# Graph layer, then top-2 routing over 16 expert feed-forwards, then normalisation

A Trainium2 kernel in raw Bass, and a series of changes to it. Each change is traced through the code, then its result is given.

The kernel runs in blocks in which each engine has its own program, and only semaphores order one engine or DMA queue against another. After the graph part, the second block normalises 6250 rows in 7 groups of 7 tiles, picks two experts per row, and scatters the rows into `xs` by indirect DMA. The expert block walks 114 tiles of 128 rows: sync loads and stores, tensor transposes and multiplies with the weights in `W`, and scalar and vector empty the banks of `PS`. Tiles alternate between two halves `u` of buffers such as `X3`, `H3`, `HT3` and `O3`. The last block gathers two expert rows per node from `ys`, weights and sums them with the normalised input and the expert bias, normalises again and stores 49 tiles.

## The inputs

The reference program's inputs, by name, type and shape:

~~~text
x: float32 [6250, 256]
src: int32 [106250]
dst: int32 [106250]
L0_gnn_W1: float32 [256, 64]
L0_gnn_b1: float32 [64]
L0_gnn_W2: float32 [64, 1024]
L0_gnn_b2: float32 [1024]
L0_ffn_gate_w: float32 [256, 16]
L0_ffn_gate_b: float32 [16]
L0_ffn_w1: float32 [16, 256, 512]
L0_ffn_b1: float32 [16, 512]
L0_ffn_w2: float32 [16, 512, 256]
L0_ffn_b2: float32 [16, 256]
L0_ffn_gamma: float32 [256]
L0_ffn_beta: float32 [256]
~~~

## The kernel

This version passes the check below. Parts that the changes do not touch are left out, as marked.

~~~python
import concourse.bass as bass
from concourse import mybir
from contextlib import ExitStack
P = 128
N, C = 6250, 256
EDGES = 106250
HID = 64
E, F = 16, 512
NT = -(-N // P)
LAST = N - (NT - 1) * P
EPS = 1e-5
EC = EDGES // P
ETAIL = EDGES - EC * P
GC = 32
NCH = 832
NG = NCH // GC
PAD_INDEX = 8191
LO_BITS = 7
BLK = -(-NCH // P)
GT = 7
NGT = NT // GT
CAP = 6400
MT = 114
XROWS = E * CAP
WCOLS = 2 * C * F // P
assert MT * P >= 2 * N + E * (P - 1) and MT % 2 == 0 and N + P <= CAP
assert NG * GC == NCH and NG % 2 == 0 and NGT * GT == NT and NGT % 2 == 1
def build(nc, x, src, dst, gW1, gb1, gW2, gb2, gate_w, gate_b, w1, b1, w2, b2, gamma, beta, out):
    fp32, bf16, fp16 = mybir.dt.float32, mybir.dt.bfloat16, mybir.dt.float16
    i32, u32 = mybir.dt.int32, mybir.dt.uint32
    ALU = mybir.AluOpType
    ACT = mybir.ActivationFunctionType
    AX = mybir.AxisListType
    ds = bass.ds
    ctx = ExitStack()
    with ctx:
        def sb(name, shape, dt):
            return ctx.enter_context(nc.sbuf_tensor(name, shape, dt))
        def sem(name):
            return ctx.enter_context(nc.semaphore(name))
        lo_rows = nc.dram_tensor("lo_rows", (NCH, P), bf16, kind="Internal").ap()
        xs = nc.dram_tensor("xs", (XROWS, C), fp32, kind="Internal").ap()
        ys = nc.dram_tensor("ys", (MT * P, C), fp32, kind="Internal").ap()
        W = sb("W", [P, E * WCOLS], fp32)
        XH = sb("XH", [P, NT, C], fp32)
        RB = 14336
        R = sb("R", [P, RB // 4], fp32)
# ... lines 48 to 67 left out
        EARLY = 4
        MIDDLE = 9
# ... lines 70 to 170 left out
        IDX = sb("IDX", [P, NT, 2], fp32)
        TOPV = sb("TOPV", [P, NT, 2], fp32)
        SLOT = sb("SLOT", [P, NT, 2], fp32)
        WT = sb("WT", [P, 2, NT], fp32)
# ... lines 175 to 187 left out
        et = sb("et", [P, 4], fp32)
        tile_e = sb("tile_e", [1, P], i32)
        tile_r = sb("tile_r", [1, P], i32)
        dbase = sb("dbase", [P, E], fp32)
        GM = sb("GM", [P, NT, E], fp32)
        SLOTI = sb("SLOTI", [P, NT, 2], i32)
        gidx = sb("gidx", [P, 4], i32)
        PS = ctx.enter_context(nc.psum_tensor("PS", [P, 8, 512], fp32))
        def wt1(e_col, k):
            return W[:, ds(e_col + k * F, F)]
        def wt2(e_col, j):
            return W[:, ds(e_col + 2 * F + j * C, C)]
        def load_expert(eng, e, done):
            eng.dma_start(W[:, e * WCOLS:e * WCOLS + 2 * F],
                          w1[e].rearrange("(p k) f -> p (k f)", k=2)).then_inc(done, 16)
            eng.dma_start(W[:, e * WCOLS + 2 * F:(e + 1) * WCOLS],
                          w2[e].rearrange("(p j) h -> p (j h)", j=4)).then_inc(done, 16)
        weights_in = sem("weights_in")
        late_in = [sem(f"late_in{e}") for e in range(MIDDLE, E)]
        experts_ready = sem("experts_ready")
        pool_mark = sem("pool_mark")
        def linker(eng, signal, start=0):
            state = [start, 0]
            def link(ins):
                state[1] += 1
                ins.then_inc(signal, 1)
                eng.wait_ge(signal, state[0] + state[1])
            def rebase(base):
                state[0], state[1] = base, 0
            link.rebase = rebase
            link.state = state
            return link
        def wait_past(eng, signal, count):
            if not isinstance(count, int) or count > 0:
                eng.wait_ge(signal, count)
        consts_set = sem("consts_set")
        pads_set = sem("pads_set")
# ... lines 225 to 264 left out
        N_CONSTS = 16
        with nc.Block() as block:
            @block.gpsimd
            def _(pool):
                pool.memset(XH[96:P, NT - 1, :], 0.0).then_inc(pads_set, 1)
                pool.wait_ge(pads_set, 1)
                pool.memset(dst_i[:, EC:NCH], PAD_INDEX).then_inc(pads_set, 1)
                pool.memset(src_i[:, EC:NCH], PAD_INDEX).then_inc(pads_set, 1)
                made = [0]
                def const(ins):
                    ins.then_inc(consts_set, 1)
                    made[0] += 1
                const(pool.iota(iota_lo, pattern=[[1, P], [0, GC]], base=0, channel_multiplier=0,
                                allow_small_or_imprecise_dtypes=True))
                const(pool.iota(iota_hi, pattern=[[1, NT], [0, GC]], base=0, channel_multiplier=0,
                                allow_small_or_imprecise_dtypes=True))
                const(pool.memset(ident[:, :], 0.0))
                const(pool.memset(identb[:, :], 0.0))
                const(pool.memset(upper[:, :], 1.0))
                const(pool.memset(onesb[:, :], 1.0))
                const(pool.memset(zerob[:, :], 0.0))
                const(pool.memset(rowmask[:, :], 1.0))
                const(pool.memset(cnt_in[:, :, :], 0.0))
                const(pool.iota(iota_p[:, :], pattern=[[0, 1]], base=0, channel_multiplier=1,
                                allow_small_or_imprecise_dtypes=True))
                const(pool.iota(iota16[:, :], pattern=[[1, E]], base=0, channel_multiplier=0,
                                allow_small_or_imprecise_dtypes=True))
                const(pool.iota(ecap[:, :], pattern=[[CAP, E]], base=0, channel_multiplier=0,
                                allow_small_or_imprecise_dtypes=True))
                pool.wait_ge(consts_set, made[0])
                for m in (ident, identb):
                    const(pool.affine_select(out=m[:, :], in_=m[:, :], compare_op=ALU.not_equal, fill=1.0,
                                             base=0, pattern=[[-1, P]], channel_multiplier=1))
                const(pool.affine_select(out=upper[:, :], in_=upper[:, :], compare_op=ALU.is_gt, fill=0.0,
                                         base=0, pattern=[[1, P]], channel_multiplier=-1))
                const(pool.affine_select(out=rowmask[:, :], in_=rowmask[:, :], compare_op=ALU.is_gt, fill=0.0,
                                         base=LAST, pattern=[[0, 1]], channel_multiplier=-1))
                assert made[0] == N_CONSTS
            @block.sync
            def _(sp):
                sp.wait_ge(pads_set, 3)
                for a, b in ((dst, dst_i), (src, src_i)):
                    sp.dma_start(b[:, 0:EC], a[0:EC * P].rearrange("(p c) -> p c", p=P)).then_inc(idx_in, 16)
                    sp.dma_start(b[0:ETAIL, EC:EC + 1],
                                 a[EC * P:EDGES].rearrange("(p c) -> p c", p=ETAIL)).then_inc(idx_in, 16)
                sp.dma_start(XH[:, 0:NT - 1, :],
                             x[0:(NT - 1) * P, :].rearrange("(t p) c -> p t c", p=P)).then_inc(x_loaded, 16)
                sp.dma_start(XH[0:LAST, NT - 1, :], x[(NT - 1) * P:N, :]).then_inc(x_loaded, 16)
                for e in range(EARLY):
                    load_expert(sp, e, weights_in)
                sp.wait_ge(loT_copied, 2)
                sp.dma_start(lo_rows[0:(BLK - 1) * P, :].rearrange("(b q) m -> q b m", q=P),
                             loT[:, 0:BLK - 1, :]).then_inc(lo_stored, 16)
                sp.dma_start(lo_rows[(BLK - 1) * P:NCH, :],
                             loT[0:NCH - (BLK - 1) * P, BLK - 1, :]).then_inc(lo_stored, 16)
                sp.wait_ge(lo_stored, 32)
                def load_lo(g, u):
                    sp.dma_start(lo_bc[:, u, :],
                                 lo_rows[ds(g * GC, GC), :].rearrange("c m -> (c m)").partition_broadcast(P)
                                 ).then_inc(lo_bc_in[u], 16)
                sp.wait_ge(idx_split, 4)
                load_lo(0, 0)
                load_lo(1, 1)
                with sp.Fori(1, NG // 2) as i:
                    for u in range(2):
                        sp.wait_ge(oht_ready, 2 * i + (u - 1))
                        load_lo(2 * i + u, u)
                sp.wait_ge(src_free, NG + 2)
                sp.dma_start(gW2_sb[0:HID, :], gW2).then_inc(gb2_in, 16)
                sp.dma_start(gb2_bc, gb2.partition_broadcast(P)).then_inc(gb2_in, 16)
# ... lines 335 to 379 left out
            def _(pe):
# ... lines 381 to 401 left out
                HC = GC // 2
# ... lines 403 to 444 left out
            def _(dve):
# ... lines 446 to 456 left out
                def onehot(into, part, values, g, size):
                    return nc.vector.tensor_tensor(into, part[:, ds(g * GC, GC)].unsqueeze(1)
                                                   .to_broadcast([P, size, GC]), values, ALU.is_equal)
# ... lines 460 to 484 left out
                PER = 2 * 12
# ... lines 486 to 520 left out
                HALF = NG // 4
# ... lines 522 to 575 left out
        e_ready = sem("e_ready")
        def pairs(eng, body):
            for u in range(2):
                body(u, 0, u, False)
            with eng.Fori(1, NGT // 2) as i:
                for u in range(2):
                    body(2 * i + u, i, u, False)
            body(NGT - 1, NGT // 2, 0, True)
        with nc.Block() as block:
            @block.sync
            def _(sp):
                for e in range(EARLY, MIDDLE):
                    load_expert(sp, e, weights_in)
                def load_x(g, i, u, last):
                    sp.wait_ge(xin_free, g + 1)
                    head = (GT - 1) * P
                    rows = LAST if last else P
                    sp.dma_start(x_in[:, u, 0:GT - 1, :],
                                 x[ds(g * (GT * P), head), :].rearrange("(t p) c -> p t c", p=P)
                                 ).then_inc(xin_in[u], 16)
                    sp.dma_start(x_in[0:rows, u, GT - 1, :], x[ds(g * (GT * P) + head, rows), :]
                                 ).then_inc(xin_in[u], 16)
                pairs(sp, load_x)
                sp.wait_ge(pads_ready, 1)
                sp.wait_ge(zrows_set, 1)
                with sp.Fori(0, E) as e:
                    row = sp.value_load(pad_i[0:1, ds(e, 1)], min_val=0, max_val=XROWS - P)
                    sp.dma_start(xs[ds(row, P), :], zrows).then_inc(pads_in, 16)
                sp.wait_ge(pads_in, 16 * E)
            @block.gpsimd
            def _(pool):
                def send(g, i, u, last):
                    pool.wait_ge(slots_ready, g + 1)
                    pool.sem_inc(pool_mark, 1)
                    for j in range(GT):
                        rows = LAST if last and j == GT - 1 else P
                        for k in range(2):
                            nc.gpsimd.indirect_dma_start(
                                out=xs[:, :], out_offset=bass.IndirectOffsetOnAxis(ap=slot_i[0:rows, u, j, k:k + 1], axis=0),
                                in_=xn[0:rows, u, j, :], in_offset=None).then_inc(xn_sent[u], 16)
                nc.gpsimd.memset(zrows, 0.0).then_inc(zrows_set, 1)
                pairs(pool, send)
            @block.scalar
            def _(act):
                def normalise(g, i, u, last):
                    act.wait_ge(var2, g + 1)
                    act.activation(sd[:, ds(g * GT, GT)], tmpa[:, ds(g * GT, GT)], ACT.Sqrt).then_inc(sd2, 1)
                    act.wait_ge(norm2, g + 1)
                    wait_past(act, xn_sent[u], (16 * 2 * GT) * i)
                    for j in range(GT):
                        row = XH[:, ds(g * GT + j, 1), :].rearrange("p o c -> p (o c)")
                        nc.scalar.activation(xn[:, u, j, :], row, ACT.Identity, bias=nmr[:, ds(g * GT + j, 1)],
                                             scale=rstd[:, ds(g * GT + j, 1)]).then_inc(xn_ready, 1)
                    wait_past(act, logits_done, g + 0)
                    for b in range(4):
                        n = 2 if b < 3 else 1
                        act.wait_ge(turned2, 4 * g + (b + 1))
                        act.activation(xnT[:, 2 * b:2 * b + n], PS[:, b, 0:n * C].rearrange("p (j k m) -> p j k m", j=n, k=2),
                                       ACT.Copy).then_inc(turned2_read, 1)
                pairs(act, normalise)
                act.wait_ge(prefixed, NGT)
                for u in range(2):
                    act.wait_ge(xn_sent[u], 16 * 2 * GT * (NGT - NGT // 2 if u == 0 else NGT // 2))
                for e in range(MIDDLE, E):
                    load_expert(act, e, late_in[e - MIDDLE])
                act.wait_ge(d_ready, 1)
                act.activation(sd[:, :], tmpa[:, :], ACT.Exp).then_inc(e_ready, 1)
            @block.tensor
            def _(pe):
                def gate(g, i, u, last):
                    for b in range(4):
                        n = 2 if b < 3 else 1
                        pe.wait_ge(xn_ready, GT * g + (2 * b + n))
                        wait_past(pe, turned2_read, 4 * g + 0)
                        for j in range(n):
                            for k in range(2):
                                last_ins = nc.tensor.transpose(
                                    PS[:, b, j * C + k * P:j * C + (k + 1) * P],
                                    xn[:, u, 2 * b + j, :].rearrange("p (c k) -> p k c", k=2)[:, k, :], ident[:, :])
                        last_ins.then_inc(turned2, 1)
                    pe.wait_ge(turned2_read, 4 * g + 4)
                    wait_past(pe, logits_read, g + 0)
                    for j in range(GT):
                        for k in range(2):
                            last_ins = nc.tensor.matmul(PS[:, 4, j * E:(j + 1) * E], xnT[:, j, k, :], gw_sb[:, k, :],
                                                        start=(k == 0), stop=(k == 1))
                    last_ins.then_inc(logits_done, 1)
                    pe.wait_ge(counted, g + 1)
                    s = cnt_in[:, :, :].rearrange("p j e -> p (j e)")
                    nc.tensor.matmul(PS[:, 5, 0:(GT + 1) * E], upper[:, :], s, start=True, stop=False)
                    for j in range(GT):
                        o = PS[:, 5, (j + 1) * E:(GT + 1) * E].rearrange("p (j e) -> p j e", e=E)
                        last_ins = nc.tensor.matmul(o, onesb[:, :], cnt_in[:, j:j + 1, :].to_broadcast([P, GT - j, E]),
                                                    start=False, stop=(j == GT - 1))
                    last_ins.then_inc(prefixed, 1)
                pairs(pe, gate)
                pe.wait_ge(tab_ready, 1)
                nc.tensor.transpose(PS[0:1, 6, 0:P], et[:, 0:1], ident[:, :])
                nc.tensor.transpose(PS[0:1, 6, P:2 * P], et[:, 1:2], ident[:, :]).then_inc(tab_turned, 1)
            @block.vector
            def _(dve):
# ... lines 677 to 679 left out
                A_STEPS, B_STEPS = 6 + 2, 3 + 1 + 2 + 2 + 4
# ... lines 681 to 701 left out
                def scale(g):
                    dve.wait_ge(sd2, g + 1)
                    nc.vector.reciprocal(rstd[:, ds(g * GT, GT)], sd[:, ds(g * GT, GT)]).then_inc(rstd2, 1)
                    dve.wait_ge(rstd2, g + 1)
                    nc.vector.scalar_tensor_tensor(nmr[:, ds(g * GT, GT)],
                                                   mv2[:, :, 0], -1.0,
                                                   rstd[:, ds(g * GT, GT)], ALU.mult, ALU.mult).then_inc(norm2, 1)
                def route(g, i, u, last=False):
                    dve.wait_ge(logits_done, g + 1)
                    link(nc.vector.tensor_tensor(logit[:, :, :], PS[:, 4, 0:GT * E].rearrange("p (j e) -> p j e", e=E),
                                                 gateb_bc[:, :].unsqueeze(1).to_broadcast([P, GT, E]), ALU.add))
                    dve.sem_inc(logits_read, 1)
                    for j in range(GT):
                        ins = nc.vector.max(top[:, j, :], logit[:, j, :])
                    link(ins)
                    nc.vector.tensor_scalar(TOPV[:, ds(g * GT, GT), :], top[:, :, 0:2], 1.0, None, ALU.mult)
                    for j in range(GT):
                        ins = nc.vector.max_index(topi[:, j, :], top[:, j, :], logit[:, j, :])
                    link(ins)
                    link(nc.vector.tensor_scalar(IDX[:, ds(g * GT, GT), :], topi[:, :, 0:2], 1.0, None, ALU.mult))
                    for k in range(2):
                        link(nc.vector.tensor_tensor(
                            oh[:, k], iota16[:, :].unsqueeze(1).to_broadcast([P, GT, E]),
                            IDX[:, ds(g * GT, GT), k:k + 1].to_broadcast([P, GT, E]), ALU.is_equal))
                    if last:
                        for k in range(2):
                            nc.vector.tensor_scalar(oh[:, k, GT - 1, :], oh[:, k, GT - 1, :], rowmask[:, :], None,
                                                    ALU.mult).then_inc(masked, 1)
                        dve.wait_ge(masked, 2)
                    nc.vector.tensor_tensor(cnt_in[:, 0:GT, :], oh[:, 0], oh[:, 1], ALU.add).then_inc(counted, 1)
                    dve.wait_ge(prefixed, g + 1)
                    link(nc.vector.tensor_tensor(posq[:, :, :], PS[:, 5, 0:GT * E].rearrange("p (j e) -> p j e", e=E),
                                                 carry[:, :].unsqueeze(1).to_broadcast([P, GT, E]), ALU.add))
                    link(nc.vector.tensor_tensor(carry[:, :], PS[:, 5, GT * E:(GT + 1) * E], carry[:, :], ALU.add))
                    for k in range(2):
                        link(nc.vector.tensor_tensor(prodq[:, :, :], oh[:, k], posq[:, :, :], ALU.mult))
                        link(nc.vector.tensor_reduce(SLOT[:, ds(g * GT, GT), k:k + 1].rearrange("p t o -> p (t o)"),
                                                     prodq[:, :, :], AX.X, ALU.add))
                    wait_past(dve, xn_sent[u], (16 * 2 * GT) * i)
                    nc.vector.tensor_scalar(slot_i[:, u], SLOT[:, ds(g * GT, GT), :], 1.0, None, ALU.mult).then_inc(slots_ready, 1)
                affine(0, 0, 0)
                scale(0)
                start = link.state[1]
                def pair(i):
                    link.rebase(i * (2 * (A_STEPS + B_STEPS)) + start)
                    affine(2 * i + 1, i, 1)
                    route(2 * i, i, 0)
                    scale(2 * i + 1)
                    affine(2 * i + 2, i + 1, 0)
                    route(2 * i + 1, i, 1)
                    scale(2 * i + 2)
                    assert link.state[1] == 2 * (A_STEPS + B_STEPS), link.state
                pair(0)
                with dve.Fori(1, NGT // 2) as i:
                    pair(i)
                link.rebase(start + (NGT // 2) * 2 * (A_STEPS + B_STEPS))
                route(NGT - 1, NGT // 2, 0, True)
                nc.vector.tensor_copy(pad_i[:, :], carry[0:1, :]).then_inc(pads_ready, 1)
                link(nc.vector.tensor_tensor(p16[:, :], carry[:, :], ecap[:, :], ALU.subtract))
                link(nc.vector.tensor_scalar(p16[:, :], p16[:, :], float(P - 1), None, ALU.add))
                link(nc.vector.tensor_copy(cnti[:, :], p16[:, :]))
# ... lines 763 to 780 left out
                dve.wait_ge(tab_turned, 1)
                link(nc.vector.tensor_copy(tile_e[:, :], PS[0:1, 6, 0:P]))
                link(nc.vector.tensor_copy(tile_r[:, :], PS[0:1, 6, P:2 * P]))
                link(nc.vector.tensor_tensor(dbase[:, :], cum[:, cur, :], nt16[:, :], ALU.subtract))
# ... lines 785 to 792 left out
        x3_in = [sem("x3_in0"), sem("x3_in1")]
        x_turned = sem("x_turned")
        xt_copied = sem("xt_copied")
        mm1_done = sem("mm1_done")
        h_copied = sem("h_copied")
        h_turned = sem("h_turned")
        relu_act = sem("relu_act")
        relu_dve = sem("relu_dve")
        mm2_done = sem("mm2_done")
        o_copied = sem("o_copied")
        o_sent = [sem("o_sent0"), sem("o_sent1")]
        pool3 = sem("pool3")
        with nc.Block() as block:
            def odd_even(eng, body):
                body(1, 1, 0)
                body(2, 0, 1)
                with eng.Fori(1, (MT - 2) // 2) as i:
                    body(2 * i + 1, 1, i)
                    body(2 * i + 2, 0, i + 1)
            @block.sync
            def _(sp):
                def load(t, u):
                    row = sp.value_load(tile_r[0:1, ds(t, 1)], min_val=0, max_val=XROWS - P)
                    sp.dma_start(X3[:, u, :], xs[ds(row, P), :]).then_inc(x3_in[u], 16)
                def store(t, u):
                    sp.wait_ge(o_copied, t + 3)
                    sp.dma_start(ys[ds(t * P, P), :], O3[:, u, :]).then_inc(o_sent[u], 16)
                load(0, 0)
                load(1, 1)
                sp.wait_ge(x_turned, 1)
                load(2, 0)
                sp.wait_ge(x_turned, 2)
                load(3, 1)
                store(0, 0)
                with sp.Fori(1, MT // 2 - 1) as i:
                    for u in range(2):
                        sp.wait_ge(x_turned, 2 * i + (u + 1))
                        load(2 * i + (u + 2), u)
                        store(2 * i + (u - 1), 1 - u)
                store(MT - 3, 1)
                store(MT - 2, 0)
                store(MT - 1, 1)
                for u in range(2):
                    sp.wait_ge(o_sent[u], 16 * (MT // 2))
            @block.tensor
            def _(pe):
                def turn_x(t, u, half):
                    pe.wait_ge(x3_in[u], 16 * half + 16)
                    cols = X3[:, u, :].rearrange("p (c k) -> p k c", k=2)
                    for k in range(2):
                        last = nc.tensor.transpose(PS[:, u, k * P:(k + 1) * P], cols[:, k, :], ident[:, :])
                    last.then_inc(x_turned, 1)
                def up(t, u, e):
                    pe.wait_ge(xt_copied, t + 1)
                    pe.wait_ge(experts_ready, e + 1)
                    for k in range(2):
                        last = nc.tensor.matmul(PS[:, 2 + u, :], XT3[:, u, k, :], wt1(e * WCOLS, k),
                                                start=(k == 0), stop=(k == 1))
                    last.then_inc(mm1_done, 1)
                def turn_h(t, u):
                    pe.wait_ge(h_copied, t + 1)
                    cols = H3[:, u, :].rearrange("p (c j) -> p j c", j=4)
                    for j in range(4):
                        last = nc.tensor.transpose(PS[:, 4 + j // 2, (j % 2) * P:(j % 2 + 1) * P], cols[:, j, :], ident[:, :])
                    last.then_inc(h_turned, 1)
                def down(t, u, e):
                    pe.wait_ge(relu_act, t + 1)
                    pe.wait_ge(relu_dve, t + 1)
                    pe.wait_ge(o_copied, t + 1)
                    for j in range(4):
                        last = nc.tensor.matmul(PS[:, 6 + u, 0:C], HT3[:, u, j, :], wt2(e * WCOLS, j),
                                                start=(j == 0), stop=(j == 3))
                    last.then_inc(mm2_done, 1)
                def expert_of(t):
                    return pe.value_load(tile_e[0:1, ds(t, 1)], min_val=0, max_val=E - 1)
                pe.sem_inc(o_copied, 2)
                pe.wait_ge(weights_in, 32 * MIDDLE)
                pe.sem_inc(experts_ready, MIDDLE)
                turn_x(0, 0, 0)
                turn_x(1, 1, 0)
                up(0, 0, expert_of(0))
                turn_h(0, 0)
                def step(t, u, i, cols, cols_before):
                    wait_past(pe, h_copied, t - 1)
                    up(t, u, cols)
                    pe.wait_ge(xt_copied, t + 0)
                    turn_x(t + 1, 1 - u, i + 1 if u == 1 else i)
                    down(t - 1, 1 - u, cols_before)
                    turn_h(t, u)
                def pair(i):
                    c = [expert_of(2 * i + n) for n in range(3)]
                    step(2 * i + 1, 1, i, c[1], c[0])
                    step(2 * i + 2, 0, i + 1, c[2], c[1])
                pair(0)
                with pe.Fori(1, (MT - 2) // 2) as i:
                    pair(i)
                pe.wait_ge(h_copied, MT - 2)
                up(MT - 1, 1, expert_of(MT - 1))
                down(MT - 2, 0, expert_of(MT - 2))
                turn_h(MT - 1, 1)
                down(MT - 1, 1, expert_of(MT - 1))
            @block.scalar
            def _(act):
                def copy_x(t, u):
                    act.wait_ge(x_turned, t + 1)
                    act.activation(XT3[:, u], PS[:, u, 0:C].rearrange("p (k m) -> p k m", k=2), ACT.Copy
                                   ).then_inc(xt_copied, 1)
                def relu(t, u):
                    act.wait_ge(h_turned, t + 1)
                    e = act.value_load(tile_e[0:1, ds(t, 1)], min_val=0, max_val=E - 1)
                    for j in (0, 1):
                        last = act.activation(HT3[:, u, j, :], PS[:, 4 + j // 2, (j % 2) * P:(j % 2 + 1) * P], ACT.Relu,
                                              bias=b1T[:, ds(e, 1), j])
                    last.then_inc(relu_act, 1)
                copy_x(0, 0)
                copy_x(1, 1)
                relu(0, 0)
                def step(t, u, i):
                    act.wait_ge(mm1_done, t + 0)
                    copy_x(t + 1, 1 - u)
                    wait_past(act, mm2_done, t - 1)
                    relu(t, u)
                odd_even(act, step)
                act.wait_ge(mm2_done, MT - 2)
                relu(MT - 1, 1)
            @block.vector
            def _(dve):
                def copy_h(t, u):
                    dve.wait_ge(mm1_done, t + 1)
                    nc.vector.tensor_copy(H3[:, u, :], PS[:, 2 + u, :]).then_inc(h_copied, 1)
                def relu(t, u):
                    dve.wait_ge(h_turned, t + 1)
                    e = dve.value_load(tile_e[0:1, ds(t, 1)], min_val=0, max_val=E - 1)
                    for j in (2, 3):
                        last = nc.vector.tensor_scalar(HT3[:, u, j, :], PS[:, 4 + j // 2, (j % 2) * P:(j % 2 + 1) * P],
                                                       b1T[:, ds(e, 1), j], 0.0, ALU.add, ALU.max)
                    last.then_inc(relu_dve, 1)
                def copy_o(t, u, half):
                    dve.wait_ge(mm2_done, t + 1)
                    wait_past(dve, o_sent[u], 16 * half)
                    nc.vector.tensor_copy(O3[:, u, :], PS[:, 6 + u, 0:C]).then_inc(o_copied, 1)
                copy_h(0, 0)
                relu(0, 0)
                def step(t, u, i):
                    wait_past(dve, h_turned, t - 1)
                    copy_h(t, u)
                    copy_o(t - 1, 1 - u, i if u == 1 else i - 1)
                    relu(t, u)
                odd_even(dve, step)
                dve.wait_ge(h_turned, MT - 2)
                copy_h(MT - 1, 1)
                copy_o(MT - 2, 0, MT // 2 - 1)
                relu(MT - 1, 1)
                copy_o(MT - 1, 1, MT // 2 - 1)
            @block.gpsimd
            def _(pool):
                for late in late_in:
                    pool.wait_ge(late, 32)
                    pool.sem_inc(experts_ready, 1)
                link = linker(pool, pool3)
                PER = 2 * 9 + 2
                with pool.Fori(0, NGT) as g:
                    link.rebase(g * PER)
                    tiles = ds(g * GT, GT)
                    for k in range(2):
                        link(nc.gpsimd.tensor_tensor(oh[:, k], iota16[:, :].unsqueeze(1).to_broadcast([P, GT, E]),
                                                     IDX[:, tiles, k:k + 1].to_broadcast([P, GT, E]), ALU.subtract))
                        pool.sem_inc(pool_mark, 1)
                        link(nc.gpsimd.tensor_scalar(oh[:, k], oh[:, k], 0.0, None, ALU.is_equal))
                        link(nc.gpsimd.tensor_tensor(prodq[:, :, :], oh[:, k],
                                                     dbase[:, :].unsqueeze(1).to_broadcast([P, GT, E]), ALU.mult))
                        for half in (8, 4, 2, 1):
                            link(nc.gpsimd.tensor_tensor(prodq[:, :, 0:half], prodq[:, :, 0:half],
                                                         prodq[:, :, half:2 * half], ALU.add))
                        link(nc.gpsimd.tensor_tensor(SLOT[:, tiles, k:k + 1], SLOT[:, tiles, k:k + 1],
                                                     prodq[:, :, 0:1], ALU.add))
                        link(nc.gpsimd.tensor_tensor(oh[:, k], oh[:, k],
                                                     WT[:, k, tiles].unsqueeze(2).to_broadcast([P, GT, E]), ALU.mult))
                    link(nc.gpsimd.tensor_tensor(GM[:, tiles, :], oh[:, 0], oh[:, 1], ALU.add))
                    link(nc.gpsimd.tensor_copy(SLOTI[:, tiles, :], SLOT[:, tiles, :]))
                    assert link.state[1] == PER, link.state
# ... lines 974 to 994 left out
        with nc.Block() as block:
            @block.sync
            def _(sp):
                sp.dma_start(gamma_bc, gamma.partition_broadcast(P)).then_inc(affine_in, 16)
                sp.dma_start(beta_bc, beta.partition_broadcast(P)).then_inc(affine_in, 16)
                def store(t, u, rows=P):
                    sp.wait_ge(out_ready, t + 1)
                    sp.dma_start(out[ds(t * P, rows), :], out4[0:rows, u, :]).then_inc(out_sent[u], 16)
                with sp.Fori(0, NT // 2) as i:
                    store(2 * i, 0)
                    store(2 * i + 1, 1)
                store(NT - 1, 0, LAST)
                sp.wait_ge(out_sent[0], 16 * (NT // 2 + 1))
                sp.wait_ge(out_sent[1], 16 * (NT // 2))
            @block.gpsimd
            def _(pool):
                nc.gpsimd.memset(pick0[96:P, 0, :], 0.0).then_inc(idx_copied, 1)
                nc.gpsimd.memset(pick1[96:P, 0, :], 0.0).then_inc(idx_copied, 1)
                pool.wait_ge(idx_copied, 2)
                pool.wait_ge(affine_in, 32)
                pool.sem_inc(acc_free, 2)
                pool.sem_inc(out_ready_free, 2)
                def pick(t, u, rows=P):
                    pool.wait_ge(acc_free, t + 1)
                    nc.gpsimd.tensor_copy(gidx[:, 2 * u:2 * u + 2],
                                          SLOTI[:, ds(t, 1), :].rearrange("p o k -> p (o k)")).then_inc(idx_copied, 1)
                    pool.wait_ge(idx_copied, t + 3)
                    pool.sem_inc(pool_mark, 1)
                    for k, into in ((0, pick0), (1, pick1)):
                        nc.gpsimd.indirect_dma_start(
                            out=into[0:rows, u, :], out_offset=None, in_=ys[:, :],
                            in_offset=bass.IndirectOffsetOnAxis(ap=gidx[0:rows, 2 * u + k:2 * u + k + 1], axis=0)
                        ).then_inc(picks_in[u], 16)
                    pool.wait_ge(out_ready_free, t + 1)
                    nc.gpsimd.tensor_tensor(x1b4[:, u, :], XH[:, ds(t, 1), :].rearrange("p o c -> p (o c)"),
                                            beta_bc, ALU.add).then_inc(x1b_ready, 1)
                with pool.Fori(0, NT // 2) as i:
                    pick(2 * i, 0)
                    pick(2 * i + 1, 1)
                pick(NT - 1, 0, LAST)
            @block.scalar
            def _(act):
                def front(t, u):
                    act.wait_ge(base_free, t + 1)
                    act.activation(gm_s[:, u, :], GM[:, ds(t, 1), :].rearrange("p o e -> p (o e)"), ACT.Copy
                                   ).then_inc(gm_copied, 1)
                    act.activation(xn4[:, u, :], XH[:, ds(t, 1), :].rearrange("p o c -> p (o c)"), ACT.Identity,
                                   bias=nmr[:, ds(t, 1)], scale=rstd[:, ds(t, 1)]).then_inc(xn4_ready, 1)
                    act.wait_ge(gm_turned, t + 1)
                    act.activation(gmT[0:E, u, :], PS[0:E, u, 0:P], ACT.Copy).then_inc(gmT_copied, 1)
                def back(t, u):
                    act.wait_ge(var4, t + 1)
                    act.activation(sd4[:, u, :], ve4[:, u, :], ACT.Sqrt).then_inc(sd4_ready, 1)
                    act.wait_ge(norm4, t + 1)
                    act.wait_ge(y4_free, t + 1)
                    act.activation(y4[:, u, :], acc4[:, u, :], ACT.Identity, bias=nm4[:, u, :],
                                   scale=rs4[:, u, :]).then_inc(y4_ready, 1)
                front(0, 0)
                with act.Fori(0, NT // 2) as i:
                    front(2 * i + 1, 1)
                    back(2 * i, 0)
                    front(2 * i + 2, 0)
                    back(2 * i + 1, 1)
                back(NT - 1, 0)
            @block.tensor
            def _(pe):
                pe.sem_inc(base_free, 2)
                def base(t, u):
                    pe.wait_ge(gm_copied, t + 1)
                    nc.tensor.transpose(PS[0:E, u, 0:P], gm_s[:, u, :], ident[:, :]).then_inc(gm_turned, 1)
                    pe.wait_ge(gmT_copied, t + 1)
                    nc.tensor.matmul(PS[:, 2 + u, 0:C], gmT[0:E, u, :], b2_sb[:, :], start=True, stop=False)
                    pe.wait_ge(xn4_ready, t + 1)
                    nc.tensor.matmul(PS[:, 2 + u, 0:C], ident[:, :], xn4[:, u, :], start=False, stop=True
                                     ).then_inc(base_done, 1)
                with pe.Fori(0, NT // 2) as i:
                    base(2 * i, 0)
                    base(2 * i + 1, 1)
                base(NT - 1, 0)
            @block.vector
            def _(dve):
                dve.wait_ge(affine_in, 32)
                dve.sem_inc(y4_free, 2)
                def gather_sum(t, u, half):
                    dve.wait_ge(base_done, t + 1)
                    dve.wait_ge(picks_in[u], 32 * half + 32)
                    nc.vector.scalar_tensor_tensor(acc4[:, u, :], pick0[:, u, :], WT[:, 0, ds(t, 1)],
                                                   PS[:, 2 + u, 0:C], ALU.mult, ALU.add).then_inc(base_free, 1)
                    dve.wait_ge(base_free, t + 3)
                    nc.vector.scalar_tensor_tensor(acc4[:, u, :], pick1[:, u, :], WT[:, 1, ds(t, 1)],
                                                   acc4[:, u, :], ALU.mult, ALU.add).then_inc(acc_step, 1)
                    dve.wait_ge(acc_step, 3 * t + 1)
                    nc.vector.bn_stats(st4[:, u, :], acc4[:, u, :]).then_inc(acc_step, 1)
                    dve.wait_ge(acc_step, 3 * t + 2)
                    dve.sem_inc(acc_free, 1)
                    nc.vector.bn_aggr(mv4[:, u, :], st4[:, u, :]).then_inc(acc_step, 1)
                    dve.wait_ge(acc_step, 3 * t + 3)
                    nc.vector.tensor_scalar(ve4[:, u, :], mv4[:, u, 1:2], EPS, None, ALU.add).then_inc(var4, 1)
                def scales(t, u):
                    dve.wait_ge(sd4_ready, t + 1)
                    nc.vector.reciprocal(rs4[:, u, :], sd4[:, u, :]).then_inc(rs4_ready, 1)
                    dve.wait_ge(rs4_ready, t + 1)
                    nc.vector.scalar_tensor_tensor(nm4[:, u, :], mv4[:, u, 0:1], -1.0, rs4[:, u, :],
                                                   ALU.mult, ALU.mult).then_inc(norm4, 1)
                def finish(t, u, half):
                    dve.wait_ge(y4_ready, t + 1)
                    wait_past(dve, out_sent[u], 16 * half)
                    nc.vector.tensor_tensor(out4[:, u, :], y4[:, u, :], gamma_bc, ALU.mult).then_inc(y4_free, 1)
                    dve.wait_ge(y4_free, t + 3)
                    dve.wait_ge(x1b_ready, t + 1)
                    nc.vector.tensor_tensor(out4[:, u, :], out4[:, u, :], x1b4[:, u, :], ALU.add
                                            ).then_inc(out_ready, 1)
                    dve.wait_ge(out_ready, t + 1)
                    dve.sem_inc(out_ready_free, 1)
                gather_sum(0, 0, 0)
                scales(0, 0)
                def pair(i):
                    gather_sum(2 * i + 1, 1, i)
                    finish(2 * i, 0, i)
                    scales(2 * i + 1, 1)
                    gather_sum(2 * i + 2, 0, i + 1)
                    finish(2 * i + 1, 1, i)
                    scales(2 * i + 2, 0)
                pair(0)
                with dve.Fori(1, NT // 2) as i:
                    pair(i)
                finish(NT - 1, 0, NT // 2)
_INS = ['x', 'src', 'dst', 'L0_gnn_W1', 'L0_gnn_b1', 'L0_gnn_W2', 'L0_gnn_b2', 'L0_ffn_gate_w', 'L0_ffn_gate_b',
        'L0_ffn_w1', 'L0_ffn_b1', 'L0_ffn_w2', 'L0_ffn_b2', 'L0_ffn_gamma', 'L0_ffn_beta']
def kernel(**inputs):
    import numpy as _np
    import concourse.bacc as _bacc
    from concourse import mybir as _mybir
    from concourse.bass_utils import run_bass_kernel_spmd as _run
    nc = _bacc.Bacc("TRN2", target_bir_lowering=False, num_devices=1)
    arrays, args = {}, []
    for name in _INS:
        a = _np.ascontiguousarray(inputs[name])
        arrays[f"in_{name}"] = a
        args.append(nc.dram_tensor(f"in_{name}", a.shape, _mybir.dt.from_np(a.dtype), kind="ExternalInput").ap())
    args.append(nc.dram_tensor("out_0", (N, C), _mybir.dt.float32, kind="ExternalOutput").ap())
    build(nc, *args)
    r = _run(nc, [arrays], core_ids=[0])
    return r.results[0]["out_0"]
~~~

## The check

Each version is built for the chip and then run in the instruction-level simulator with its race detector on. The run must end, and the outputs must be finite and agree with the reference within bounds. A version can fail by a data race (a PSUM bank conflict among them), a semaphore race, a deadlock, NaN or inf, wrong values, a read of memory that it has not written, or a refusal by the build. The simulator fills memory that was never written with NaN and refuses most reads of bytes that still belong to an earlier tile.

## Change 1, to the kernel above

~~~diff
--- before.py
+++ after.py
@@ -203,8 +203,6 @@
             eng.dma_start(W[:, e * WCOLS + 2 * F:(e + 1) * WCOLS],
                           w2[e].rearrange("(p j) h -> p (j h)", j=4)).then_inc(done, 16)
         weights_in = sem("weights_in")
-        late_in = [sem(f"late_in{e}") for e in range(MIDDLE, E)]
-        experts_ready = sem("experts_ready")
         pool_mark = sem("pool_mark")
         def linker(eng, signal, start=0):
             state = [start, 0]
@@ -601,6 +599,11 @@
                 with sp.Fori(0, E) as e:
                     row = sp.value_load(pad_i[0:1, ds(e, 1)], min_val=0, max_val=XROWS - P)
                     sp.dma_start(xs[ds(row, P), :], zrows).then_inc(pads_in, 16)
+                sp.wait_ge(prefixed, NGT)
+                for u in range(2):
+                    sp.wait_ge(xn_sent[u], 16 * 2 * GT * (NGT - NGT // 2 if u == 0 else NGT // 2))
+                for e in range(MIDDLE, E):
+                    load_expert(sp, e, weights_in)
                 sp.wait_ge(pads_in, 16 * E)
             @block.gpsimd
             def _(pool):
@@ -633,11 +636,6 @@
                         act.activation(xnT[:, 2 * b:2 * b + n], PS[:, b, 0:n * C].rearrange("p (j k m) -> p j k m", j=n, k=2),
                                        ACT.Copy).then_inc(turned2_read, 1)
                 pairs(act, normalise)
-                act.wait_ge(prefixed, NGT)
-                for u in range(2):
-                    act.wait_ge(xn_sent[u], 16 * 2 * GT * (NGT - NGT // 2 if u == 0 else NGT // 2))
-                for e in range(MIDDLE, E):
-                    load_expert(act, e, late_in[e - MIDDLE])
                 act.wait_ge(d_ready, 1)
                 act.activation(sd[:, :], tmpa[:, :], ACT.Exp).then_inc(e_ready, 1)
             @block.tensor
@@ -842,11 +840,10 @@
                     for k in range(2):
                         last = nc.tensor.transpose(PS[:, u, k * P:(k + 1) * P], cols[:, k, :], ident[:, :])
                     last.then_inc(x_turned, 1)
-                def up(t, u, e):
+                def up(t, u, e_col):
                     pe.wait_ge(xt_copied, t + 1)
-                    pe.wait_ge(experts_ready, e + 1)
                     for k in range(2):
-                        last = nc.tensor.matmul(PS[:, 2 + u, :], XT3[:, u, k, :], wt1(e * WCOLS, k),
+                        last = nc.tensor.matmul(PS[:, 2 + u, :], XT3[:, u, k, :], wt1(e_col, k),
                                                 start=(k == 0), stop=(k == 1))
                     last.then_inc(mm1_done, 1)
                 def turn_h(t, u):
@@ -855,22 +852,21 @@
                     for j in range(4):
                         last = nc.tensor.transpose(PS[:, 4 + j // 2, (j % 2) * P:(j % 2 + 1) * P], cols[:, j, :], ident[:, :])
                     last.then_inc(h_turned, 1)
-                def down(t, u, e):
+                def down(t, u, e_col):
                     pe.wait_ge(relu_act, t + 1)
                     pe.wait_ge(relu_dve, t + 1)
                     pe.wait_ge(o_copied, t + 1)
                     for j in range(4):
-                        last = nc.tensor.matmul(PS[:, 6 + u, 0:C], HT3[:, u, j, :], wt2(e * WCOLS, j),
+                        last = nc.tensor.matmul(PS[:, 6 + u, 0:C], HT3[:, u, j, :], wt2(e_col, j),
                                                 start=(j == 0), stop=(j == 3))
                     last.then_inc(mm2_done, 1)
-                def expert_of(t):
-                    return pe.value_load(tile_e[0:1, ds(t, 1)], min_val=0, max_val=E - 1)
+                def expert_cols(t):
+                    return pe.value_load(tile_e[0:1, ds(t, 1)], min_val=0, max_val=E - 1) * WCOLS
                 pe.sem_inc(o_copied, 2)
-                pe.wait_ge(weights_in, 32 * MIDDLE)
-                pe.sem_inc(experts_ready, MIDDLE)
+                pe.wait_ge(weights_in, 32 * E)
                 turn_x(0, 0, 0)
                 turn_x(1, 1, 0)
-                up(0, 0, expert_of(0))
+                up(0, 0, expert_cols(0))
                 turn_h(0, 0)
                 def step(t, u, i, cols, cols_before):
                     wait_past(pe, h_copied, t - 1)
@@ -880,17 +876,17 @@
                     down(t - 1, 1 - u, cols_before)
                     turn_h(t, u)
                 def pair(i):
-                    c = [expert_of(2 * i + n) for n in range(3)]
+                    c = [expert_cols(2 * i + n) for n in range(3)]
                     step(2 * i + 1, 1, i, c[1], c[0])
                     step(2 * i + 2, 0, i + 1, c[2], c[1])
                 pair(0)
                 with pe.Fori(1, (MT - 2) // 2) as i:
                     pair(i)
                 pe.wait_ge(h_copied, MT - 2)
-                up(MT - 1, 1, expert_of(MT - 1))
-                down(MT - 2, 0, expert_of(MT - 2))
+                up(MT - 1, 1, expert_cols(MT - 1))
+                down(MT - 2, 0, expert_cols(MT - 2))
                 turn_h(MT - 1, 1)
-                down(MT - 1, 1, expert_of(MT - 1))
+                down(MT - 1, 1, expert_cols(MT - 1))
             @block.scalar
             def _(act):
                 def copy_x(t, u):
@@ -946,9 +942,6 @@
                 copy_o(MT - 1, 1, MT // 2 - 1)
             @block.gpsimd
             def _(pool):
-                for late in late_in:
-                    pool.wait_ge(late, 32)
-                    pool.sem_inc(experts_ready, 1)
                 link = linker(pool, pool3)
                 PER = 2 * 9 + 2
                 with pool.Fori(0, NGT) as g:
~~~

The loads of experts MIDDLE to E-1 move from the scalar queue to the sync queue, and one wait on weights_in replaces late_in and experts_ready. Two things are to be checked: whether the sync waits on prefixed and xn_sent cover every earlier use of the W columns being loaded, and whether 32 * E on weights_in is reachable and covers every read through wt1 and wt2.

The scalar engine's last copy into `xnT` brings `turned2_read` to 4 × 7 = 28. The tensor engine waits `4 * g + 4` before the logit matmuls, then waits on `counted`, and only then increments `prefixed`. The scalar queue is a strict FIFO, and the Trainium skill's "TensorE: Matmul & The Clock Gate" states that matmuls complete in program order. So `prefixed` at 7 closes the scalar writes of `xn` and `xnT` and the tensor reads of both. The loads had this same wait on `prefixed` on the scalar queue. The `xn_sent` thresholds, 4 × 224 = 896 and 3 × 224 = 672, are everything sent. Against vector, tensor and Pool the loads keep the thresholds they had.

`weights_in` collects 128 in the first block, 160 at the start of the second and 224 from the new loop: 512, which is `32 * E`. It is the sum of all 32 transfers, so it is reached exactly when each has landed. No wait before the loads depends on them. Every `wt1` and `wt2` read follows that wait, and the last expert's columns end at 30720 + 2048 = 32768, the width of `W`.

Verdict: it passes the check.

Result: the version passed the check.

## Change 2, on top of change 1

~~~diff
--- before.py
+++ after.py
@@ -1012,7 +1012,6 @@
                     nc.gpsimd.tensor_copy(gidx[:, 2 * u:2 * u + 2],
                                           SLOTI[:, ds(t, 1), :].rearrange("p o k -> p (o k)")).then_inc(idx_copied, 1)
                     pool.wait_ge(idx_copied, t + 3)
-                    pool.sem_inc(pool_mark, 1)
                     for k, into in ((0, pick0), (1, pick1)):
                         nc.gpsimd.indirect_dma_start(
                             out=into[0:rows, u, :], out_offset=None, in_=ys[:, :],
@@ -1075,13 +1074,12 @@
                                                    PS[:, 2 + u, 0:C], ALU.mult, ALU.add).then_inc(base_free, 1)
                     dve.wait_ge(base_free, t + 3)
                     nc.vector.scalar_tensor_tensor(acc4[:, u, :], pick1[:, u, :], WT[:, 1, ds(t, 1)],
-                                                   acc4[:, u, :], ALU.mult, ALU.add).then_inc(acc_step, 1)
-                    dve.wait_ge(acc_step, 3 * t + 1)
+                                                   acc4[:, u, :], ALU.mult, ALU.add).then_inc(acc_free, 1)
+                    dve.wait_ge(acc_free, t + 3)
                     nc.vector.bn_stats(st4[:, u, :], acc4[:, u, :]).then_inc(acc_step, 1)
-                    dve.wait_ge(acc_step, 3 * t + 2)
-                    dve.sem_inc(acc_free, 1)
+                    dve.wait_ge(acc_step, 2 * t + 1)
                     nc.vector.bn_aggr(mv4[:, u, :], st4[:, u, :]).then_inc(acc_step, 1)
-                    dve.wait_ge(acc_step, 3 * t + 3)
+                    dve.wait_ge(acc_step, 2 * t + 2)
                     nc.vector.tensor_scalar(ve4[:, u, :], mv4[:, u, 1:2], EPS, None, ALU.add).then_inc(var4, 1)
                 def scales(t, u):
                     dve.wait_ge(sd4_ready, t + 1)
@@ -1091,7 +1089,7 @@
                                                    ALU.mult, ALU.mult).then_inc(norm4, 1)
                 def finish(t, u, half):
                     dve.wait_ge(y4_ready, t + 1)
-                    wait_past(dve, out_sent[u], 16 * half)
+                    dve.wait_ge(out_sent[u], 16 * half)
                     nc.vector.tensor_tensor(out4[:, u, :], y4[:, u, :], gamma_bc, ALU.mult).then_inc(y4_free, 1)
                     dve.wait_ge(y4_free, t + 3)
                     dve.wait_ge(x1b_ready, t + 1)
@@ -1101,16 +1099,13 @@
                     dve.sem_inc(out_ready_free, 1)
                 gather_sum(0, 0, 0)
                 scales(0, 0)
-                def pair(i):
+                with dve.Fori(0, NT // 2) as i:
                     gather_sum(2 * i + 1, 1, i)
                     finish(2 * i, 0, i)
                     scales(2 * i + 1, 1)
                     gather_sum(2 * i + 2, 0, i + 1)
                     finish(2 * i + 1, 1, i)
                     scales(2 * i + 2, 0)
-                pair(0)
-                with dve.Fori(1, NT // 2) as i:
-                    pair(i)
                 finish(NT - 1, 0, NT // 2)
 _INS = ['x', 'src', 'dst', 'L0_gnn_W1', 'L0_gnn_b1', 'L0_gnn_W2', 'L0_gnn_b2', 'L0_ffn_gate_w', 'L0_ffn_gate_b',
         'L0_ffn_w1', 'L0_ffn_b1', 'L0_ffn_w2', 'L0_ffn_b2', 'L0_ffn_gamma', 'L0_ffn_beta']
~~~

In the last block, acc_free is incremented by the second accumulation, acc_step counts two per tile, the pool_mark increment goes, and the vector loop starts at zero. Two things are to be checked: whether acc_free at t + 3 proves that acc4 is written and pick0 and pick1 are read, and whether the indirect DMAs still read gidx only after its copy has completed.

Pool gives `acc_free` 2, and each tile's second accumulation gives 1. When vector waits for `t + 3`, it has issued t + 1 such accumulations, so the count is met only when tile t's has completed and `acc4` is written. The first accumulation, which reads `pick0`, is complete earlier through `base_free` at `t + 3`. Pool's wait for `t + 1` thus means tile t - 2 has read both picks of the same `u`. `acc_step` gets `bn_stats` and `bn_aggr`, two per tile, matching `2 * t + 1` and `2 * t + 2`.

The copy into `gidx` increments `idx_copied`; with two memsets, `t + 3` includes this tile's copy. The Trainium skill's DMA page says a DMA's wait is done on its issuing sequencer before dispatch, and both indirect DMAs follow this wait on Pool. The dropped `pool_mark` increment stood after it. `gidx` is rewritten two tiles later, past `acc_free`, after `picks_in[u]` proved its DMAs done.

The loop makes 24 passes. At i = 0 `out_sent[u]` is asked for 0, which holds, and neither half of `out4` has a store pending.

Verdict: it passes the check.

Result: the version passed the check.

## Change 3, to the kernel above

~~~diff
--- before.py
+++ after.py
@@ -842,11 +842,10 @@
                     for k in range(2):
                         last = nc.tensor.transpose(PS[:, u, k * P:(k + 1) * P], cols[:, k, :], ident[:, :])
                     last.then_inc(x_turned, 1)
-                def up(t, u, e):
+                def up(t, u, e_col):
                     pe.wait_ge(xt_copied, t + 1)
-                    pe.wait_ge(experts_ready, e + 1)
                     for k in range(2):
-                        last = nc.tensor.matmul(PS[:, 2 + u, :], XT3[:, u, k, :], wt1(e * WCOLS, k),
+                        last = nc.tensor.matmul(PS[:, 2 + u, :], XT3[:, u, k, :], wt1(e_col, k),
                                                 start=(k == 0), stop=(k == 1))
                     last.then_inc(mm1_done, 1)
                 def turn_h(t, u):
~~~

The function up takes a parameter e_col, passes it straight to wt1, and no longer waits on experts_ready; its callers are untouched. Two things are to be checked: whether each read of W by up comes after the load of that expert has landed, and whether the value that expert_of supplies is the starting column that wt1 needs.

`wt1` reads `W[:, ds(e_col + k * F, F)]`, and the callers still pass `expert_of(t)`, a number from 0 to 15. The largest column touched is 15 + 512 + 511 = 1038, inside expert 0's 2048 columns. Those are covered by `pe.wait_ge(weights_in, 32 * MIDDLE)`, so the reads by `up` meet landed bytes.

`wt1` needs the column e × 2048, as `wt2(e * WCOLS, j)` still gets in `down`. For every expert above 0 the first product therefore uses wrong weights. That is a fault of values, seen only when outputs are compared after the run.

`down` fails earlier, during the run. It waits on `relu_act`, `relu_dve` and `o_copied`, none of which follows the landing of experts 9 to 15. Experts 9 to 15 come on the scalar queue and count on `late_in`; Pool turns that into `experts_ready`, which the tensor program now increments by `MIDDLE` and never waits on. The removed wait in `up`, earlier in the same program, had also protected `down`. Now `down` on a tile of expert 9 reads its second-layer columns unordered with the DMA writing them: a data race on `W`, real on a chip too.

Verdict: it fails with a data race.

Result: the version failed with a data race.

~~~text
RaceCondition: Single-core race (core 0)
READ(W) without proper synchronization with prior op WRITE(W) that updates late_in9 to 32, but this READ only waited on late_in9 >= 0. The prior op is SDMA packets on HWDGE queue of Activation (qActDynamicHW) engines 0,1,2,3,4,5,6,7,8,9,10,11,12,13,14,15 (#7 on engine 0).
Prior Instruction I-1899 : ACT DMACopy out=[dt.float32@W_set+19456:[[32768, 128], [1, 1024]]] in=[dt.float32@in_L0_ffn_w2_set+1179648:[[1024, 128], [1, 1024]]] queue=qActDynamicHW mode=Copy oob_is_err=True cce_op=AluOpType.bypass single_packet=False ant_dge_precooked=True  update:S[late_in9]+=16
[cut]
~~~

## Change 4, on top of change 1

~~~diff
--- before.py
+++ after.py
@@ -817,17 +817,11 @@
                     sp.dma_start(ys[ds(t * P, P), :], O3[:, u, :]).then_inc(o_sent[u], 16)
                 load(0, 0)
                 load(1, 1)
-                sp.wait_ge(x_turned, 1)
-                load(2, 0)
-                sp.wait_ge(x_turned, 2)
-                load(3, 1)
-                store(0, 0)
-                with sp.Fori(1, MT // 2 - 1) as i:
+                with sp.Fori(0, MT // 2 - 1) as i:
                     for u in range(2):
                         sp.wait_ge(x_turned, 2 * i + (u + 1))
                         load(2 * i + (u + 2), u)
-                        store(2 * i + (u - 1), 1 - u)
-                store(MT - 3, 1)
+                        store(2 * i + u, u)
                 store(MT - 2, 0)
                 store(MT - 1, 1)
                 for u in range(2):
@@ -850,7 +844,7 @@
                     pe.wait_ge(h_copied, t + 1)
                     cols = H3[:, u, :].rearrange("p (c j) -> p j c", j=4)
                     for j in range(4):
-                        last = nc.tensor.transpose(PS[:, 4 + j // 2, (j % 2) * P:(j % 2 + 1) * P], cols[:, j, :], ident[:, :])
+                        last = nc.tensor.transpose(PS[:, 4 + u, j * P:(j + 1) * P], cols[:, j, :], ident[:, :])
                     last.then_inc(h_turned, 1)
                 def down(t, u, e_col):
                     pe.wait_ge(relu_act, t + 1)
@@ -868,20 +862,16 @@
                 turn_x(1, 1, 0)
                 up(0, 0, expert_cols(0))
                 turn_h(0, 0)
-                def step(t, u, i, cols, cols_before):
-                    wait_past(pe, h_copied, t - 1)
-                    up(t, u, cols)
+                def step(t, u, half):
+                    pe.wait_ge(h_copied, t - 1)
+                    up(t, u, expert_cols(t))
                     pe.wait_ge(xt_copied, t + 0)
-                    turn_x(t + 1, 1 - u, i + 1 if u == 1 else i)
-                    down(t - 1, 1 - u, cols_before)
+                    turn_x(t + 1, 1 - u, half if u == 1 else half)
+                    down(t - 1, 1 - u, expert_cols(t - 1))
                     turn_h(t, u)
-                def pair(i):
-                    c = [expert_cols(2 * i + n) for n in range(3)]
-                    step(2 * i + 1, 1, i, c[1], c[0])
-                    step(2 * i + 2, 0, i + 1, c[2], c[1])
-                pair(0)
-                with pe.Fori(1, (MT - 2) // 2) as i:
-                    pair(i)
+                with pe.Fori(0, (MT - 2) // 2) as i:
+                    step(2 * i + 1, 1, i + 1)
+                    step(2 * i + 2, 0, i + 1)
                 pe.wait_ge(h_copied, MT - 2)
                 up(MT - 1, 1, expert_cols(MT - 1))
                 down(MT - 2, 0, expert_cols(MT - 2))
~~~

The expert block's sync and tensor loops start at zero, each store follows the load two tiles ahead, and turn_h writes tile parity u to bank 4 + u. Two things are to be checked: whether load and store on sync can always advance with x_turned and o_copied, and whether both relu functions read each transposed block where turn_h puts it in PS.

`store(t, u)` needs `o_copied` at `t + 3`: 2 from tensor plus t + 1 copies, so tile t's `copy_o`. That needs `down(t)`, which tensor runs after `turn_x(t + 2)`. Sync issues `load(t + 2)` just before `store(t)`, and that load needs only `x_turned` at t + 1. The 56 passes load tiles 2 to 113 and store 0 to 111, and two stores follow. The circle never closes, so sync advances. For `turn_x`, tile 2i + 2 asks `x3_in[0]` for 16 × (i + 2), its own load.

`turn_h` now puts block j at `PS[:, 4 + u, j * P:(j + 1) * P]`, four blocks in one bank. Both `relu` functions still read `PS[:, 4 + j // 2, (j % 2) * P:(j % 2 + 1) * P]`. On an even tile scalar finds blocks 0 and 1 in bank 4, but vector reads bank 5, where later even tiles find blocks 0 and 1 of the preceding odd tile. On an odd tile scalar reads the preceding even tile's blocks, and vector takes blocks 0 and 1 as 2 and 3. Blocks 2 and 3, in columns 256 to 511, are never read. The accesses are ordered, so `HT3` is simply filled with wrong hidden values.

Verdict: it gives wrong values.

Result: the version gave wrong values.

~~~text
output 0 (6250, 256): relative error 6.464e-02 (under 2e-2 is asked for); farthest at (1636, 29): 3.4229578971862793 for 11.17922306060791
~~~

## Change 5, on top of change 1

~~~diff
--- before.py
+++ after.py
@@ -929,12 +929,12 @@
                     nc.vector.tensor_copy(O3[:, u, :], PS[:, 6 + u, 0:C]).then_inc(o_copied, 1)
                 copy_h(0, 0)
                 relu(0, 0)
-                def step(t, u, i):
-                    wait_past(dve, h_turned, t - 1)
-                    copy_h(t, u)
-                    copy_o(t - 1, 1 - u, i if u == 1 else i - 1)
-                    relu(t, u)
-                odd_even(dve, step)
+                with dve.Fori(0, (MT - 2) // 2) as i:
+                    for t, u in ((2 * i + 1, 1), (2 * i + 2, 0)):
+                        dve.wait_ge(h_turned, t - 1)
+                        copy_h(t, u)
+                        copy_o(t - 1, 1 - u, i)
+                        relu(t, u)
                 dve.wait_ge(h_turned, MT - 2)
                 copy_h(MT - 1, 1)
                 copy_o(MT - 2, 0, MT // 2 - 1)
@@ -1091,7 +1091,7 @@
                                                    ALU.mult, ALU.mult).then_inc(norm4, 1)
                 def finish(t, u, half):
                     dve.wait_ge(y4_ready, t + 1)
-                    wait_past(dve, out_sent[u], 16 * half)
+                    dve.wait_ge(out_sent[u], 16 * half)
                     nc.vector.tensor_tensor(out4[:, u, :], y4[:, u, :], gamma_bc, ALU.mult).then_inc(y4_free, 1)
                     dve.wait_ge(y4_free, t + 3)
                     dve.wait_ge(x1b_ready, t + 1)
@@ -1101,16 +1101,13 @@
                     dve.sem_inc(out_ready_free, 1)
                 gather_sum(0, 0, 0)
                 scales(0, 0)
-                def pair(i):
+                with dve.Fori(0, NT // 2) as i:
                     gather_sum(2 * i + 1, 1, i)
                     finish(2 * i, 0, i)
                     scales(2 * i + 1, 1)
                     gather_sum(2 * i + 2, 0, i + 1)
                     finish(2 * i + 1, 1, i)
                     scales(2 * i + 2, 0)
-                pair(0)
-                with dve.Fori(1, NT // 2) as i:
-                    pair(i)
                 finish(NT - 1, 0, NT // 2)
 _INS = ['x', 'src', 'dst', 'L0_gnn_W1', 'L0_gnn_b1', 'L0_gnn_W2', 'L0_gnn_b2', 'L0_ffn_gate_w', 'L0_ffn_gate_b',
         'L0_ffn_w1', 'L0_ffn_b1', 'L0_ffn_w2', 'L0_ffn_b2', 'L0_ffn_gamma', 'L0_ffn_beta']
~~~

Two vector loops, in the expert block and the last block, lose their peeled first pair and run from zero, with the waits on h_turned and out_sent now unconditional. Two things are to be checked: whether copy_o, given i for both parities, waits on o_sent until the previous store from its half of O3 is done, and whether the waits with threshold zero at i = 0 are satisfied and harmless.

`copy_o(t - 1, 1 - u, i)` handles tile 2i with half 0 and tile 2i + 1 with half 1. Before tile 2i, half 0 was stored for tiles 0, 2, up to 2i - 2, which is i stores of 16; before tile 2i + 1, half 1 likewise had i. So `16 * half` names exactly the previous store from that half of `O3`. The next store on the same `o_sent[u]` needs `o_copied` from the very copy that waits here, so no later DMA can fill the count. After 56 passes the tail asks for 16 × 56, the stores of tiles 0 to 110 and 1 to 111.

At i = 0 the waits ask `h_turned` for 2i = 0, and `o_sent[u]` and `out_sent[u]` for 0. A semaphore is never below zero, so all pass. None had to protect anything: `H3[:, 1]`, both halves of `O3` and both halves of `out4` have no earlier tile in flight. From t = 2 on, `h_turned` at t - 1 covers tile t - 2, the previous user of that half of `H3`. In the last block 24 passes finish tiles 0 to 47, and `finish(NT - 1, 0, NT // 2)` asks for 16 × 24, matching the even tiles 0 to 46.

Verdict: it passes the check.

Result: the version passed the check.

## Change 6, on top of change 1

~~~diff
--- before.py
+++ after.py
@@ -735,12 +735,12 @@
                         link(nc.vector.tensor_tensor(prodq[:, :, :], oh[:, k], posq[:, :, :], ALU.mult))
                         link(nc.vector.tensor_reduce(SLOT[:, ds(g * GT, GT), k:k + 1].rearrange("p t o -> p (t o)"),
                                                      prodq[:, :, :], AX.X, ALU.add))
-                    wait_past(dve, xn_sent[u], (16 * 2 * GT) * i)
+                    dve.wait_ge(xn_sent[u], (16 * 2 * GT) * i)
                     nc.vector.tensor_scalar(slot_i[:, u], SLOT[:, ds(g * GT, GT), :], 1.0, None, ALU.mult).then_inc(slots_ready, 1)
                 affine(0, 0, 0)
                 scale(0)
                 start = link.state[1]
-                def pair(i):
+                with dve.Fori(0, NGT // 2) as i:
                     link.rebase(i * (2 * (A_STEPS + B_STEPS)) + start)
                     affine(2 * i + 1, i, 1)
                     route(2 * i, i, 0)
@@ -749,9 +749,6 @@
                     route(2 * i + 1, i, 1)
                     scale(2 * i + 2)
                     assert link.state[1] == 2 * (A_STEPS + B_STEPS), link.state
-                pair(0)
-                with dve.Fori(1, NGT // 2) as i:
-                    pair(i)
                 link.rebase(start + (NGT // 2) * 2 * (A_STEPS + B_STEPS))
                 route(NGT - 1, NGT // 2, 0, True)
                 nc.vector.tensor_copy(pad_i[:, :], carry[0:1, :]).then_inc(pads_ready, 1)
@@ -802,9 +799,7 @@
         pool3 = sem("pool3")
         with nc.Block() as block:
             def odd_even(eng, body):
-                body(1, 1, 0)
-                body(2, 0, 1)
-                with eng.Fori(1, (MT - 2) // 2) as i:
+                with eng.Fori(0, (MT - 2) // 2) as i:
                     body(2 * i + 1, 1, i)
                     body(2 * i + 2, 0, i + 1)
             @block.sync
~~~

The peeled first pair is folded into the loop in the vector routing code and in odd_even, so both loops start at zero. Two things are to be checked: whether link.rebase gives the right base for every pass, from i = 0 to the final route, and whether the waits on xn_sent, mm2_done and h_turned have the right threshold in every pass, zero included.

`route` makes 1 + 1 + 1 + 1 + 2 + 1 + 1 + 4 = 12 linked steps, which is `B_STEPS`, and `A_STEPS` is 8. The assertion in the loop body requires 2 × (8 + 12) = 40 per pass, checked while building. `start` is read from `link.state[1]` after `affine(0, 0, 0)` and `scale(0)`. Pass i therefore begins at start + 40i, the value given to `link.rebase`; at i = 0 that is `start` itself. `NGT // 2` is 3, and the final rebase uses start + 120, the count after passes 0, 1 and 2.

A group sends 14 DMAs of 16, or 224. Before group 2i or 2i + 1, the same half of `slot_i` was sent for i groups, so `xn_sent[u]` at 224i is exact; the last route asks for 672, groups 0, 2 and 4. In `odd_even`, t runs from 1 to 112 in 56 passes. `mm2_done` and `h_turned` at t - 1 cover tile t - 2, the previous user of that half of `HT3` or `H3`. At t = 1 they ask for 0, with no previous user. `copy_o` gets i for u = 1 and (i + 1) - 1 = i for u = 0, never negative.

Verdict: it passes the check.

Result: the version passed the check.
